# A change to a kernel

A Trainium2 kernel in Tile for eight cores. Each change is traced through the code before it is run; then its result is given, and at the end why.

## The inputs

From the reference program:

~~~python
kernel_name = 'mk_prb_d2_jaxref_r8_2960ca'
~~~

The reference program's inputs, by name, type and shape, before any split over the cores:

~~~text
L0_attn_hidden_states: bfloat16 [8, 256, 512]
L0_attn_qkv_w: bfloat16 [12288, 512]
L0_attn_out_w: bfloat16 [512, 4096]
L0_attn_gate_w: bfloat16 [4096, 512]
L0_attn_norm_w: bfloat16 [4096]
L0_ffn_router_w: bfloat16 [512, 16]
L0_ffn_router_b: bfloat16 [16]
L0_ffn_router_bias: bfloat16 [16]
L0_ffn_ew1: bfloat16 [16, 512, 128]
L0_ffn_eb1: bfloat16 [16, 128]
L0_ffn_ew2: bfloat16 [16, 512, 128]
L0_ffn_eb2: bfloat16 [16, 128]
L0_ffn_ew3: bfloat16 [16, 128, 512]
L0_ffn_eb3: bfloat16 [16, 512]
L0_ffn_sw1: bfloat16 [512, 256]
L0_ffn_sb1: bfloat16 [256]
L0_ffn_sw2: bfloat16 [512, 256]
L0_ffn_sb2: bfloat16 [256]
L0_ffn_sw3: bfloat16 [256, 512]
L0_ffn_sb3: bfloat16 [512]
L1_attn_Wqkv: bfloat16 [512, 384]
L1_attn_bqkv: bfloat16 [384]
L1_attn_Wo: bfloat16 [128, 512]
L1_attn_bo: bfloat16 [512]
L1_ffn_A: bfloat16 [64, 16, 512]
L1_ffn_B: bfloat16 [64, 512, 16]
L1_ffn_Wr: bfloat16 [64, 512]
~~~

## The kernel

This version passes the check below.

~~~python
import numpy as np
import ml_dtypes
import concourse.bass as bass
from concourse import mybir
from concourse.masks import make_identity
from concourse.libnrt import PhysicalAddress, get_dma_mask_from_physical, logical_to_physical_core_id
BF = mybir.dt.bfloat16
F32 = mybir.dt.float32
AF = mybir.ActivationFunctionType
ALU = mybir.AluOpType
AX = mybir.AxisListType
RG = [list(range(8))]
ALL = ("core_a", "core_b", "hbm")
NE = 16
def input_shard_spec():
    return {
        "L0_attn_qkv_w": (ALL, None),
        "L0_attn_out_w": (None, ALL),
        "L0_attn_gate_w": (ALL, None),
        "L0_attn_norm_w": (ALL,),
        "L1_ffn_A": (None, ALL, None),
    }
def _decay_table():
    heads, block_layers = 32, 32
    base = 1.0 / 2.0 ** (8.0 / heads)
    factor = 1.0 - 1 / (block_layers - 1 + 1e-05) + 1e-05
    slope = base ** (np.arange(heads, dtype=np.float64) + 1.0) * factor
    j = np.arange(128)[:, None]
    i = np.arange(128)[None, :]
    d0 = np.where(i >= j, np.exp(-slope[:, None, None] * np.maximum(i - j, 0)), 0.0)
    d1 = np.exp(-slope[:, None, None] * (128 + i - j))
    t = np.stack([d0, d1], axis=1)
    t = t.reshape(8, 4, 2, 128, 128).transpose(0, 3, 1, 2, 4)
    return np.ascontiguousarray(t).astype(ml_dtypes.bfloat16)
def _slot_table():
    t = np.zeros((16, 33), np.float32)
    t[:, 0:16] = np.arange(16)[:, None] < np.arange(16)[None, :]
    t[:, 16:32] = np.arange(16)[None, :]
    t[:, 32] = np.arange(16)
    return t.astype(ml_dtypes.bfloat16)
def kernel(tc, ins, outs):
    nc = tc.nc
    V, S, G, T, SY = nc.vector, nc.scalar, nc.gpsimd, nc.tensor, nc.sync
    x = ins["L0_attn_hidden_states"]
    out = outs[0]
    stab_d = nc.inline_tensor(_slot_table(), name="slot_tab")
    decay = nc.inline_tensor(_decay_table(), name="decay_tab")
    from contextlib import ExitStack
    with ExitStack() as es:
        P = lambda name, bufs=1: es.enter_context(tc.sbuf_pool(name=name, bufs=bufs))
        cst = P("cst")
        sb = P("sb")
        wk = P("wk", 2)
        wexp = P("wexp", 3)
        ps = es.enter_context(tc.psum_pool(name="ps", bufs=3))
        def pj():
            return ps.tile([128, 512], F32, name="pj", tag="pj", bufs=3)
        def pjT():
            return ps.tile([128, 1024], BF, name="pjT", tag="pj", bufs=3)
        xo = sb.tile([128, 2, 512], BF, name="xo")
        wnat = sb.tile([128, 12, 512], BF, name="wnat", tag="u16")
        qw = ins["L0_attn_qkv_w"].rearrange("(m p) d -> p m d", p=128)
        xl = sb.tile([128, 4, 512], BF, name="xl", tag="w3a")
        xTl = sb.tile([128, 4, 4, 128], BF, name="xTl", tag="hga")
        qw3 = qw.rearrange("p (h w) d -> p h w d", w=3)
        wn3 = wnat[:].rearrange("p (h w) d -> p h w d", w=3)
        for b in range(2):
            SY.dma_start(out=xl[:, b, :], in_=x[b, 0:128, :])
        SY.dma_start(out=wn3[:, :, 2, :], in_=qw3[:, :, 2, :])
        for b in range(2, 4):
            SY.dma_start(out=xl[:, b, :], in_=x[b, 0:128, :])
        for h in range(4):
            SY.dma_start(out=wn3[:, h, 0:2, :], in_=qw3[:, h, 0:2, :])
        pid = nc.sync.partition_id()
        SY.dma_start(out=xo[:], in_=x[bass.ds(pid, 1)].rearrange("o (t p) d -> (o p) t d", t=2))
        ident = cst.tile([128, 128], BF, name="ident")
        make_identity(nc, ident[:])
        ones1 = cst.tile([128, 1], BF, name="ones1")
        V.memset(ones1[:], 1.0)
        onesb = cst.tile([16, 16], BF, name="onesb")
        V.memset(onesb[:], 1.0)
        mhalf = cst.tile([128, 1], F32, name="mhalf")
        V.memset(mhalf[:], -0.5)
        er = [sb.tile([128, 2, 8, 258], BF, name=f"er{t}") for t in range(2)]
        kv1 = sb.tile([128, 4, 4, 512], BF, name="kv1")
        rcv0 = sb.tile([128, 2, 8, 258], BF, name="rcv0")
        aT = sb.tile([128, 8, 4, 128], BF, name="aT")
        every = [er[t][:].rearrange("p z r f -> p (z r f)")[:, 0:4096].rearrange("p (r k i) -> p r k i", r=8, k=4) for t in range(2)]
        rcv = [rcv0, er[0]]
        allo = [kv1[:, 2 * t:2 * t + 2].rearrange("p a b d -> p (a b) d") for t in range(2)]
        cc = es.enter_context(tc.collective(replica_groups=RG, shared_outs=[er[0][:], er[1][:], rcv0[:], kv1[:], aT[:]], sems=10))
        def layernorm(src, dst):
            ln_apply(src, dst, *ln_stats(src))
        def ln_stats(src):
            st = wk.tile([128, 6], F32, name="lnst", tag="lnst")
            V.bn_stats(st[:], src)
            return ln_tail(st[:])
        def ln_apply(src, dst, mv, rs):
            V.tensor_scalar(dst, src, mv[:, 0:1], rs[:], op0=ALU.subtract, op1=ALU.mult)
        def ln_tail(st, eps=True):
            mv = wk.tile([128, 2], F32, name="lnmv", tag="lnmv")
            rs = wk.tile([128, 1], F32, name="lnrs", tag="lnrs")
            V.bn_aggr(mv[:], st)
            if eps:
                V.tensor_scalar(mv[:, 1:2], mv[:, 1:2], 1e-5, None, op0=ALU.add)
            G.tensor_tensor(rs[:], mv[:, 1:2], mhalf[:], op=ALU.pow)
            return mv, rs
        xn = [sb.tile([128, 512], BF, name=f"xn{t}", tag=f"xn{t}") for t in range(2)]
        xnT = sb.tile([128, 2, 4, 128], BF, name="xnT")
        incs = []
        def gather_half(t):
            pt = pjT()
            for k in range(4):
                T.transpose(pt[:, k * 128:(k + 1) * 128], xn[t][:, k::4], ident[:])
            V.tensor_copy(xnT[:, t].rearrange("p k i -> p (k i)"), pt[:, 0:512])
            incs.append(cc.remote_dma_broadcast_einops(
                every[t].rearrange("p r k i -> p r (k i)"), xnT[:, t].rearrange("p k i -> p (k i)"),
                remote_sem=cc.sems[t], repeat="R P F -> S P R F"))
        man = tc.manual_schedule(engines={mybir.EngineType.PE, mybir.EngineType.DVE, mybir.EngineType.Activation})
        man.__enter__()
        S.preload_act_table(AF.Silu)
        warm = ps.tile([128, 512], F32, name="at", tag="at", bufs=1)
        def busy(n):
            for _ in range(n):
                T.matmul(warm[:, 0:128], lhsT=ident[:], rhs=ident[:], start=True, stop=True)
        busy(32)
        stats = [ln_stats(xl[:, b, :]) for b in range(2)]
        def xap(b):
            ln_apply(xl[:, b, :], xl[:, b, :], *stats[b])
        def xtr(b):
            pt = ps.tile([128, 1024], BF, name="scT", tag="sc", bufs=2)
            for k in range(4):
                T.transpose(pt[:, k * 128:(k + 1) * 128], xl[:, b, k::4], ident[:])
            S.copy(xTl[:, b].rearrange("p k i -> p (k i)"), pt[:, 0:512])
        gnat = sb.tile([128, 4, 512], BF, name="gnat", tag="gnat")
        SY.dma_start(out=gnat[:], in_=ins["L0_attn_gate_w"].rearrange("(m p) d -> p m d", p=128))
        mask = sb.tile([128, 4, 2, 128], BF, name="mask")
        SY.dma_start(out=mask[:], in_=decay[bass.ds(pid, 1)].rearrange("o j h k i -> (o j) h k i"))
        onat = sb.tile([128, 4, 512], BF, name="onat", tag="onat")
        SY.dma_start(out=onat[:], in_=ins["L0_attn_out_w"].rearrange("(m p) d -> p m d", p=128))
        rwt = sb.tile([128, 4, 16], BF, name="rwt")
        SY.dma_start(out=rwt[:], in_=ins["L0_ffn_router_w"].rearrange("(p k) e -> p k e", k=4))
        rbb = sb.tile([128, 2, 16], BF, name="rbb")
        SY.dma_start(out=rbb[:, 0, :], in_=ins["L0_ffn_router_b"].rearrange("(o e) -> o e", o=1).broadcast_to([128, 16]))
        SY.dma_start(out=rbb[:, 1, :], in_=ins["L0_ffn_router_bias"].rearrange("(o e) -> o e", o=1).broadcast_to([128, 16]))
        rows = sb.tile([16, 128], BF, name="rows")
        V.memset(rows[:], 0.0)
        SY.dma_start(out=rows[0:4, :], in_=ins["L0_attn_norm_w"].rearrange("(a b) -> a b", b=128))
        SY.dma_start(out=rows[4:6, :], in_=ins["L0_ffn_sb1"].rearrange("(a b) -> a b", b=128))
        SY.dma_start(out=rows[6:8, :], in_=ins["L0_ffn_sb2"].rearrange("(a b) -> a b", b=128))
        SY.dma_start(out=rows[8:11, :], in_=ins["L1_attn_bqkv"].rearrange("(a b) -> a b", b=128))
        stab = sb.tile([16, 33], BF, name="stab")
        SY.dma_start(out=stab[:], in_=stab_d[:, :])
        eb12 = sb.tile([16, 2, 128], BF, name="eb12")
        SY.dma_start(out=eb12[:, 0, :], in_=ins["L0_ffn_eb1"][:, :])
        SY.dma_start(out=eb12[:, 1, :], in_=ins["L0_ffn_eb2"][:, :])
        sw12 = sb.tile([128, 2, 4, 256], BF, name="sw12", tag="sw12")
        SY.dma_start(out=sw12[:, 0], in_=ins["L0_ffn_sw1"].rearrange("(p k) e -> p k e", k=4))
        SY.dma_start(out=sw12[:, 1], in_=ins["L0_ffn_sw2"].rearrange("(p k) e -> p k e", k=4))
        sw3 = sb.tile([128, 2, 512], BF, name="sw3")
        SY.dma_start(out=sw3[:], in_=ins["L0_ffn_sw3"].rearrange("(c p) e -> p c e", p=128))
        eb3 = sb.tile([16, 512], BF, name="eb3")
        SY.dma_start(out=eb3[:], in_=ins["L0_ffn_eb3"][:, :])
        brow = sb.tile([128, 2, 512], BF, name="brow")
        SY.dma_start(out=brow[:, 0, :], in_=ins["L0_ffn_sb3"].rearrange("(o e) -> o e", o=1).broadcast_to([128, 512]))
        SY.dma_start(out=brow[:, 1, :], in_=ins["L1_attn_bo"].rearrange("(o e) -> o e", o=1).broadcast_to([128, 512]))
        wqk = sb.tile([128, 8, 4, 128], BF, name="wqk")
        wv = sb.tile([128, 4, 4, 128], BF, name="wv")
        wg = sb.tile([128, 4, 4, 128], BF, name="wg")
        wo = sb.tile([128, 4, 512], BF, name="wo")
        cols = cst.tile([128, 16], F32, name="cols")
        nws = cst.tile([128, 4], F32, name="nws")
        qb = cst.tile([128, 1], F32, name="qb")
        scl = 1.0 / np.sqrt(128.0)
        eng = [0]
        def evac(o, i):
            eng[0] ^= 1
            if eng[0]:
                S.copy(o, i)
            else:
                V.tensor_copy(o, i)
        def qk_w(h, e):
            pt = pjT()
            for c in range(2):
                for k in range(4):
                    T.transpose(pt[:, (c * 4 + k) * 128:(c * 4 + k + 1) * 128], wnat[:, 3 * h + c, k::4], ident[:])
            (V.tensor_copy if e is V else S.copy)(wqk[:, 2 * h:2 * h + 2].rearrange("p a k o -> p (a k o)"), pt[:])
        def v_w(kk):
            pt = pjT()
            for k in range(2):
                for h in range(4):
                    T.transpose(pt[:, (k * 4 + h) * 128:(k * 4 + h + 1) * 128], wnat[:, 3 * h + 2, 2 * kk + k::4], ident[:])
            (V.tensor_copy if kk else S.copy)(wv[:, 2 * kk:2 * kk + 2].rearrange("p k h o -> p (k h o)"), pt[:])
        def other_weights():
            for hh in range(2):
                pt = pjT()
                for c in range(2):
                    for k in range(4):
                        T.transpose(pt[:, (c * 4 + k) * 128:(c * 4 + k + 1) * 128], gnat[:, hh * 2 + c, k::4], ident[:])
                evac(wg[:, 2 * hh:2 * hh + 2].rearrange("p a k o -> p (a k o)"), pt[:])
                yield
            pt = pjT()
            T.transpose(pt[:, 0:16], rows[:], ident[0:16, 0:16])
            V.tensor_copy(cols[:], pt[:, 0:16])
            V.tensor_scalar(nws[:], cols[:, 0:4], 0.5, None, op0=ALU.mult)
            V.tensor_scalar(qb[:], cols[:, 8:9], float(scl), None, op0=ALU.mult)
            for h in range(4):
                pt = pjT()
                for m in range(4):
                    T.transpose(pt[:, m * 128:(m + 1) * 128], onat[:, m, h * 128:(h + 1) * 128], ident[:])
                V.tensor_scalar(wo[:, h, :], pt[:, 0:512], nws[:, h:h + 1], None, op0=ALU.mult)
                yield
        kT = [[sb.tile([128, 4, 512], BF, name=f"kT{c}")[:] for c in range(2)], [kv1[:, c] for c in range(2)]]
        vt = [[sb.tile([128, 4, 512], BF, name=f"vt{c}")[:] for c in range(2)], [kv1[:, 2 + c] for c in range(2)]]
        snd = [None, None]
        def proj_steps(p, c, st):
            xT = xTl[:] if (p, c) == (0, 0) else every[p][:, 4 * c:4 * c + 4]
            rhs = [xT[:, :, k, :] for k in range(4)]
            qT = wk.tile([128, 4, 512], BF, name="qT", tag="qT")
            gs = wk.tile([128, 4, 512], BF, name="gs", tag="gs")
            st["q"], st["g"] = qT, gs
            def vstep(b):
                pv = pj()
                for k in range(4):
                    T.matmul(pv[:], lhsT=xT[:, b, k, :], rhs=wv[:, k].rearrange("p h o -> p (h o)"),
                             start=(k == 0), stop=(k == 3))
                S.activation(vt[p][c][:, b, :], pv[:], AF.Silu)
            def qstep(h, w):
                pq = pj()
                for k in range(4):
                    T.matmul(pq[:], lhsT=wqk[:, 2 * h + w, k, :], rhs=rhs[k], start=(k == 0), stop=(k == 3))
                S.activation((qT if w == 0 else kT[p][c])[:, h, :], pq[:], AF.Silu)
            def gstep(h):
                pg = pj()
                for k in range(4):
                    T.matmul(pg[:], lhsT=wg[:, h, k, :], rhs=rhs[k], start=(k == 0), stop=(k == 3))
                S.activation(gs[:, h, :], pg[:], AF.Tanh, scale=0.5)
            vs = [(vstep, b) for b in range(4)]
            hs = [[(qstep, h, 0), (qstep, h, 1), (gstep, h)] for h in range(4)]
            if (p, c) == (0, 0):
                order = vs + hs[0][:2] + hs[1][:2] + hs[2][:2] + [hs[0][2], hs[1][2]] + hs[3][:2] + [hs[2][2], hs[3][2]]
            else:
                order = vs + hs[0] + hs[1] + hs[2] + hs[3]
            for f, *a in order:
                f(*a)
                yield
        def att_steps(p, c, st):
            if c == 0:
                snd[p] = sb.tile([128, 2, 8, 258], BF, name=f"snd{p}", tag="snd")
                V.memset(snd[p][:, 1, :, 256:258], 0.0)
            qT, gs = st["q"], st["g"]
            gd_t = wk.tile([128, 4, 512], BF, name="gated", tag="gated", bufs=1)
            last, pos = (p, c) == (1, 1), []
            pss = ps.tile([128, 512], F32, name="op", tag="op", bufs=2)
            def ssq(h, sq):
                for b in range(4):
                    T.matmul(pss[:, b * 4 + h:b * 4 + h + 1], lhsT=sq[:, b * 128:(b + 1) * 128], rhs=ones1[:],
                             start=True, stop=True)
            def part(z, b):
                return pos[2 * z + b // 2][:, (b % 2) * 256:(b % 2) * 256 + 256]
            def proj_out(heads, zs=range(2)):
                for z in zs:
                    for b in range(4):
                        for hh in heads:
                            T.matmul(part(z, b), lhsT=gd_t[:, hh, b * 128:(b + 1) * 128], rhs=wo[:, hh, z * 256:(z + 1) * 256],
                                     start=(hh == 0 and b % 2 == 0), stop=(hh == 3 and b % 2 == 1))
            late = None
            for h in range(4):
                sms = []
                for jc in range(p + 1):
                    psc = ps.tile([128, 512], F32, name="sc", tag="sc", bufs=2)
                    for b in range(4):
                        T.matmul(psc[:, b * 128:(b + 1) * 128], lhsT=kT[jc][c][:, h, b * 128:(b + 1) * 128],
                                 rhs=qT[:, h, b * 128:(b + 1) * 128], start=True, stop=True)
                    sm_t = wk.tile([128, 4, 128], BF, name="smt", tag=f"smt{jc}", bufs=2)
                    mk = mask[:, h, p - jc, :].rearrange("p (o i) -> p o i", o=1).broadcast_to([128, 4, 128])
                    V.tensor_tensor(sm_t[:], psc[:].rearrange("p (b i) -> p b i", b=4), mk, op=ALU.mult)
                    sms.append(sm_t)
                yield
                if last and h == 3:
                    for i in range(4):
                        pos.append(ps.tile([128, 512], F32, name="op", tag="op", bufs=2) if i == 0 else pj())
                    proj_out(range(2))
                pat = ps.tile([128, 512], F32, name="at", tag="at", bufs=1)
                for b in range(4):
                    for jc in range(p + 1):
                        T.matmul(pat[:, b * 128:(b + 1) * 128], lhsT=vt[jc][c][:, b, h * 128:(h + 1) * 128],
                                 rhs=sms[jc][:, b, :], start=(jc == 0), stop=(jc == p))
                V.scalar_tensor_tensor(gd_t[:, h, :], gs[:, h, :], 1.0, pat[:], op0=ALU.add, op1=ALU.mult)
                sq = wk.tile([128, 512], BF, name="sq", tag="sq")
                S.activation(sq[:], pat[:], AF.Square)
                if late is not None:
                    ssq(h - 1, late)
                late = sq
                if last and h == 3:
                    proj_out([2])
                yield
            if last:
                proj_out([3], [0])
            ssq(3, late)
            sst = wk.tile([128, 4, 1], F32, name="sst", tag="sst")
            V.tensor_reduce(sst[:].rearrange("p b o -> p (b o)"), pss[:, 0:16].rearrange("p (b h) -> p b h", h=4),
                            axis=AX.X, op=ALU.add)
            hi = snd[p][:, 0, 4 * c:4 * c + 4, 256:257]
            V.tensor_copy(hi, sst[:])
            V.tensor_tensor(snd[p][:, 0, 4 * c:4 * c + 4, 257:258], sst[:], hi, op=ALU.subtract)
            if last:
                for z in range(2):
                    if z == 1:
                        proj_out([3], [1])
                    for i in range(2):
                        (V.tensor_copy if z and i == 0 else S.copy)(snd[p][:, z, 4 * c + 2 * i:4 * c + 2 * i + 2, 0:256],
                                                         pos[2 * z + i][:].rearrange("p (b f) -> p b f", b=2))
                    send(1, z)
                    yield
                return
            for b in range(4):
                po = ps.tile([128, 512], F32, name="op", tag="op", bufs=2)
                for h in range(4):
                    T.matmul(po[:], lhsT=gd_t[:, h, b * 128:(b + 1) * 128], rhs=wo[:, h, :], start=(h == 0), stop=(h == 3))
                S.copy(snd[p][:, :, 4 * c + b, 0:256], po[:].rearrange("p (z f) -> p z f", z=2))
                yield
        sent = []
        def send(p, z):
            sent.append(cc.remote_dma_broadcast_einops(rcv[p][:, z], snd[p][:, z], remote_sem=cc.sems[2 + p * (1 + z)],
                                                       rearrange="R P S F -> S P R F"))
        def weave(*gens):
            live = list(gens)
            while live:
                for g in list(live):
                    for _ in range(g[1]):
                        try:
                            next(g[0])
                        except StopIteration:
                            live.remove(g)
                            break
        def chain(*gens):
            for g in gens:
                yield from g
        gT = sb.tile([16, 2, 128], BF, name="gT")
        selb = sb.tile([16, 16], BF, name="selb")
        idi = sb.tile([1, 17], mybir.dt.int32, name="idi")
        bsl = sb.tile([128, 32], F32, name="bsl")
        def router_steps():
            pr = pj()
            for t in range(2):
                for k in range(4):
                    T.matmul(pr[:, t * 16:(t + 1) * 16], lhsT=xnT[:, t, k, :], rhs=rwt[:, k, :], start=(k == 0), stop=(k == 3))
            yield
            rt = lambda n, *d, dt=F32: wk.tile([128, 2, *d], dt, name=n, tag=n, bufs=1)
            lg, ex, sc, sel, gt = rt("lg", 16), rt("ex", 16), rt("scr", 16), rt("sel", 16), rt("gt", 16, dt=BF)
            mx, sm, rsm = rt("mx"), rt("sm"), rt("rsm")
            gm, g8, s8, pen = rt("gm", 8), rt("g8", 8), rt("s8", 8), rt("pen", 4)
            V.tensor_tensor(lg[:], pr[:, 0:32].rearrange("p (t e) -> p t e", t=2),
                            rbb[:, 0, :].rearrange("p (o e) -> p o e", o=1).broadcast_to([128, 2, 16]), op=ALU.add)
            V.tensor_reduce(mx[:], lg[:], axis=AX.X, op=ALU.max, negate=True)
            for t in range(2):
                S.activation(ex[:, t, :], lg[:, t, :], AF.Exp, bias=mx[:, t:t + 1], accum_out=sm[:, t:t + 1])
            yield
            V.reciprocal(rsm[:], sm[:])
            for t in range(2):
                V.scalar_tensor_tensor(sc[:, t, :], ex[:, t, :], rsm[:, t:t + 1], rbb[:, 1, :], op0=ALU.mult, op1=ALU.add)
            V.memset(gm[:, :, 4:8], -3e38)
            V.tensor_reduce(gm[:, :, 0:4], sc[:].rearrange("p t (g e) -> p t g e", g=4), axis=AX.X, op=ALU.max)
            for t in range(2):
                V.max(g8[:, t, :], gm[:, t, :])
            for t in range(2):
                V.tensor_scalar(pen[:, t, :], gm[:, t, 0:4], g8[:, t, 1:2], -3e38, op0=ALU.is_lt, op1=ALU.mult)
            yield
            for t in range(2):
                V.tensor_tensor(sel[:, t, :].rearrange("p (g e) -> p g e", g=4), sc[:, t, :].rearrange("p (g e) -> p g e", g=4),
                                pen[:, t, :].rearrange("p (g o) -> p g o", o=1).broadcast_to([128, 4, 4]), op=ALU.add)
            for t in range(2):
                V.max(s8[:, t, :], sel[:, t, :])
            for t in range(2):
                V.scalar_tensor_tensor(gt[:, t, :], sel[:, t, :], s8[:, t, 1:2], sc[:, t, :], op0=ALU.is_ge, op1=ALU.mult)
            yield
            yield
            pt = pjT()
            for t in range(2):
                T.transpose(pt[0:16, t * 128:(t + 1) * 128], gt[:, t, :], ident[:])
            V.tensor_copy(gT[:].rearrange("e t i -> e (t i)"), pt[0:16, 0:256])
            gTf = gT[:].rearrange("e t i -> e (t i)")
            nz = wk.tile([16, 256], BF, name="nz", tag="nz", bufs=1)
            cnt = wk.tile([16, 1], F32, name="cnt", tag="cnt", bufs=1)
            V.tensor_scalar(nz[:], gTf, 0.0, None, op0=ALU.not_equal, op1=ALU.add, accum_out=cnt[:])
            flag = wk.tile([16, 1], BF, name="flag", tag="flag", bufs=1)
            V.tensor_scalar(flag[:], cnt[:], 0.5, None, op0=ALU.is_gt)
            yield
            pm = pj()
            T.matmul(pm[0:16, 0:1], lhsT=stab[:, 0:16], rhs=flag[:], start=True, stop=True)
            T.matmul(pm[0:16, 1:2], lhsT=onesb[:], rhs=flag[:], start=True, stop=True)
            pms = wk.tile([16, 2], F32, name="pms", tag="pms", bufs=1)
            V.tensor_copy(pms[:], pm[0:16, 0:2])
            dd = wk.tile([16, 3], F32, name="dd", tag="dd", bufs=1)
            V.scalar_tensor_tensor(dd[:, 0:1], pms[:, 0:1], -2.0, pms[:, 1:2], op0=ALU.mult, op1=ALU.add)
            V.tensor_tensor(dd[:, 1:2], dd[:, 0:1], stab[:, 32:33], op=ALU.add)
            V.scalar_tensor_tensor(dd[:, 2:3], flag[:], 0.5, dd[:, 1:2], op0=ALU.is_lt, op1=ALU.mult)
            pos = wk.tile([16, 1], F32, name="pos", tag="pos", bufs=1)
            V.tensor_tensor(pos[:], dd[:, 2:3], pms[:, 0:1], op=ALU.add)
            V.tensor_scalar(selb[:], stab[:, 16:32], pos[:], None, op0=ALU.is_equal)
            yield
            pm = pj()
            T.matmul(pm[0:1, 0:16], lhsT=stab[:, 32:33], rhs=selb[:], start=True, stop=True)
            T.matmul(pm[0:1, 16:17], lhsT=flag[:], rhs=onesb[:, 0:1], start=True, stop=True)
            V.tensor_copy(idi[:], pm[0:1, 0:17])
            yield
            pm = pj()
            for w in range(2):
                T.matmul(pm[:, w * 16:(w + 1) * 16], lhsT=eb12[:, w, :], rhs=selb[:], start=True, stop=True)
            V.tensor_copy(bsl[:], pm[:, 0:32])
        base = [sb.tile([128, 512], F32, name=f"base{t}") for t in range(2)]
        for t in range(2):
            G.tensor_tensor(base[t][:], xo[:, t, :], brow[:, 0, :], op=ALU.add)
        NS = 6
        H = {}
        why = "slot order is a permutation of 0..15"
        def up(i, s, L, b1, b2):
            ph = pj()
            for w in range(2):
                for k in range(4):
                    T.matmul(ph[:, w * 256:(w + 1) * 256], lhsT=L(w, k), rhs=xnT[:, :, k, :], start=(k == 0), stop=(k == 3))
            s1 = wk.tile([128, 256], BF, name="s1", tag="s1", bufs=2)
            S.activation(s1[:], ph[:, 0:256], AF.Silu, bias=b1)
            if s is not None:
                pg = ps.tile([128, 512], F32, name="sc", tag="sc", bufs=2)
                T.matmul(pg[:, 0:256], lhsT=selb[:, s:s + 1].broadcast_to([16, 128]), rhs=gT[:].rearrange("e t i -> e (t i)"),
                         start=True, stop=True)
                s1g = wk.tile([128, 256], BF, name="s1g", tag="s1g", bufs=2)
                V.tensor_tensor(s1g[:], s1[:], pg[:, 0:256], op=ALU.mult)
            else:
                s1g = s1
            V.scalar_tensor_tensor(H["hga"][:, i, :], ph[:, 256:512], b2, s1g[:], op0=ALU.add, op1=ALU.mult)
        def routed_up(i, s):
            e = nc.values_load(idi[0:1, s:s + 1], engines=[mybir.EngineType.SP], min_val=0, max_val=15,
                               skip_runtime_bounds_check_because=why)
            w12 = wexp.tile([128, 2, 4, 128], BF, name="w12", tag="w12")
            SY.dma_start(out=w12[:, 0], in_=ins["L0_ffn_ew1"][bass.ds(e, 1)].rearrange("o (p k) i -> (o p) k i", k=4))
            SY.dma_start(out=w12[:, 1], in_=ins["L0_ffn_ew2"][bass.ds(e, 1)].rearrange("o (p k) i -> (o p) k i", k=4))
            SY.dma_start(out=H["w3a"][:, i, :], in_=ins["L0_ffn_ew3"][bass.ds(e, 1)].rearrange("o p i -> (o p) i"))
            up(i, s, lambda w, k: w12[:, w, k, :], bsl[:, s:s + 1], bsl[:, 16 + s:17 + s])
        def more(lo, hi):
            for s in range(lo, hi):
                routed_up(s - lo, s)
            for t in range(2):
                py = pj()
                for i in range(hi - lo):
                    T.matmul(py[:], lhsT=H["hga"][:, i, t * 128:(t + 1) * 128], rhs=H["w3a"][:, i, :], start=(i == 0), stop=(i == hi - lo - 1))
                V.tensor_tensor(base[t][:], py[:], base[t][:], op=ALU.add)
        def shared_steps():
            for c in range(2):
                up(NS + c, None, lambda w, k: sw12[:, w, k, c * 128:(c + 1) * 128], cols[:, 4 + c:5 + c], cols[:, 6 + c:7 + c])
                yield
        def expert_steps():
            for s in range(NS):
                routed_up(s, s)
                yield
            for t in range(2):
                py = pj()
                for c in range(2):
                    T.matmul(py[:], lhsT=H["hga"][:, NS + c, t * 128:(t + 1) * 128], rhs=sw3[:, c, :], start=(c == 0), stop=False)
                T.matmul(py[:], lhsT=gT[:, t, :], rhs=eb3[:], start=False, stop=False)
                for s in range(NS):
                    T.matmul(py[:], lhsT=H["hga"][:, s, t * 128:(t + 1) * 128], rhs=H["w3a"][:, s, :], start=False, stop=(s == NS - 1))
                V.tensor_tensor(base[t][:], py[:], base[t][:], op=ALU.add)
                yield
        def rare_experts():
            nact = nc.values_load(idi[0:1, 16:17], min_val=0, max_val=16, skip_runtime_bounds_check_because="a count of 16 flags")
            with tc.If(nact > NS):
                more(NS, NS + 2)
                with tc.If(nact > NS + 2):
                    more(NS + 2, NS + 6)
                    more(NS + 6, NE)
        L1 = {}
        def a_gather():
            an = wk.tile([128, 512], BF, name="an", tag="an", bufs=1)
            for z in range(2):
                SY.dma_start(out=an[z * 64:(z + 1) * 64, :], in_=ins["L1_ffn_A"][:, z, :])
            aown = wk.tile([128, 512], BF, name="aown", tag="aown", bufs=1)
            pt = pjT()
            for k in range(4):
                T.transpose(pt[:, k * 128:(k + 1) * 128], an[:, k * 128:(k + 1) * 128], ident[:])
            evac(aown[:], pt[:, 0:512])
            inc = cc.remote_dma_broadcast_einops(aT[:].rearrange("p r k i -> p r (k i)"), aown[:],
                                                 remote_sem=cc.sems[9], repeat="R P F -> S P R F")
            cc.wait_inc(cc.sems[9], inc, acquire=[aT[:]])
            yield
        def l1_weights():
            w1o = sb.tile([128, 2048], BF, name="w1o", tag="sw12")
            L1["wq"] = w1o[:, 0:1536].rearrange("p (k e) -> p k e", k=4)
            L1["wo"] = w1o[:, 1536:2048]
            SY.dma_start(out=L1["wq"], in_=ins["L1_attn_Wqkv"].rearrange("(k p) e -> p k e", k=4))
            SY.dma_start(out=L1["wo"], in_=ins["L1_attn_Wo"][:, :])
            wrn = sb.tile([64, 512], BF, name="wrn", tag="xn0")
            SY.dma_start(out=wrn[:], in_=ins["L1_ffn_Wr"][:, :])
            bsb = sb.tile([128, 8192], BF, name="bsb", tag="u16")
            bn = ins["L1_ffn_B"].rearrange("k d r -> k (d r)")
            SY.dma_start(out=bsb[0:64, :], in_=bn)
            SY.dma_start(out=bsb[64:128, 0:8191], in_=bn[:, 1:8192])
            L1["bv"] = bsb[:].rearrange("p (d r) -> p d r", r=16)
            wrT = sb.tile([128, 4, 64], BF, name="wrT")
            L1["wr"] = wrT
            pt = pjT()
            for k in range(4):
                T.transpose(pt[:, k * 64:(k + 1) * 64], wrn[:, k * 128:(k + 1) * 128], ident[0:64, 0:64])
            evac(wrT[:].rearrange("p k o -> p (k o)"), pt[:, 0:256])
            yield
        q1 = sb.tile([128, 256], BF, name="q1")
        k1 = sb.tile([128, 256], BF, name="k1")
        vp = sb.tile([128, 2, 512], BF, name="vp")
        xT1 = [None, None]
        gTT1 = [None, None]
        def l1_front(t):
            pas = []
            def sum_half(z):
                pa = pj()
                for r in range(8):
                    T.matmul(pa[:, 0:256], lhsT=ident[:], rhs=rcv[t][:, z, r, 0:256], start=(r == 0), stop=(r == 7))
                pas.append(pa[:, 0:256])
            if t == 0:
                sm = sb.tile([128, 512], F32, name="xsum")
                smv = sm[:].rearrange("p (z f) -> p z f", z=2)
                G.tensor_tensor(smv, rcv[0][:, :, 0, 0:256], rcv[0][:, :, 1, 0:256], op=ALU.add)
                for r in range(2, 8):
                    G.tensor_tensor(smv, smv, rcv[0][:, :, r, 0:256], op=ALU.add)
                pas = [sm[:, 0:256], sm[:, 256:512]]
            else:
                sum_half(0)
            ss = wk.tile([128, 1], F32, name="ss", tag="ss")
            V.tensor_reduce(ss[:], rcv[t][:, 0, :, 256:258], axis=AX.XY, op=ALU.add)
            rr = wk.tile([128, 1], F32, name="rr", tag="rr")
            V.tensor_scalar(ss[:], ss[:], 1.0 / 4096, 1e-5, op0=ALU.mult, op1=ALU.add)
            G.tensor_tensor(rr[:], ss[:], mhalf[:], op=ALU.pow)
            yield
            if t == 1:
                sum_half(1)
                yield
            st = wk.tile([128, 2, 6], F32, name="lnst2", tag="lnst2")
            for z in range(2):
                bz = base[t][:, z * 256:(z + 1) * 256]
                V.scalar_tensor_tensor(bz, pas[z], rr[:], bz, op0=ALU.mult, op1=ALU.add)
                V.bn_stats(st[:, z, :], bz)
                if z == 0:
                    V.tensor_scalar(st[:, 0, 2:3], st[:, 0, 2:3], 512 * 1e-5, None, op0=ALU.add)
                    yield
            xn1 = wk.tile([128, 512], BF, name="xn1", tag="xn1")
            mv, rs = ln_tail(st[:], False)
            xT = wk.tile([128, 4, 128], BF, name="xT", tag="xT")
            xT1[t] = xT
            for z in range(2):
                V.tensor_scalar(xn1[:, z * 256:(z + 1) * 256], base[t][:, z * 256:(z + 1) * 256], mv[:, 0:1], rs[:],
                                op0=ALU.subtract, op1=ALU.mult)
            G.tensor_tensor(base[t][:], base[t][:], brow[:, 1, :], op=ALU.add)
            yield
            for z in range(2):
                pt = pjT()
                for k in range(2):
                    kk = 2 * z + k
                    T.transpose(pt[:, k * 128:(k + 1) * 128], xn1[:, kk * 128:(kk + 1) * 128], ident[:])
                (S.copy if z == 0 else V.tensor_copy)(xT[:, 2 * z:2 * z + 2].rearrange("p k i -> p (k i)"), pt[:, 0:256])
                yield
        def l1_router(t):
            xT = xT1[t]
            pr = ps.tile([128, 512], F32, name="at", tag="at", bufs=1)
            for k in range(4):
                T.matmul(pr[:, 0:64], lhsT=xT[:, k, :], rhs=L1["wr"][:, k, :], start=(k == 0), stop=(k == 3))
            yield
            scs = pr[:, 0:64]
            m1 = wk.tile([128, 8], F32, name="m1", tag="m1")
            m2 = wk.tile([128, 8], F32, name="m2", tag="m2")
            tmp = wk.tile([128, 64], F32, name="tmp64", tag="tmp64")
            V.max(m1[:], scs)
            nm = wk.tile([128, 1], F32, name="nm", tag="nm")
            V.tensor_scalar(nm[:], m1[:, 0:1], -1.0, None, op0=ALU.mult)
            yield
            ee = wk.tile([128, 64], F32, name="ee", tag="ee")
            S.activation(ee[:], scs, AF.Exp, bias=nm[:])
            yield
            V.match_replace(tmp[:], m1[:], scs, -3e38)
            V.max(m2[:], tmp[:])
            yield
            em = wk.tile([128, 64], F32, name="em", tag="em")
            sg = wk.tile([128, 1], F32, name="sg", tag="sg")
            V.scalar_tensor_tensor(em[:], scs, m2[:, 7:8], ee[:], op0=ALU.is_ge, op1=ALU.mult, accum_out=sg[:])
            yield
            rg = wk.tile([128, 1], F32, name="rg", tag="rg")
            V.reciprocal(rg[:], sg[:])
            g2 = wk.tile([128, 2, 64], BF, name="g2", tag="g2")
            V.tensor_scalar(g2[:], em[:].rearrange("p (o e) -> p o e", o=1).broadcast_to([128, 2, 64]), rg[:], 2.0,
                            op0=ALU.mult, op1=ALU.mult)
            yield
            ptg = ps.tile([128, 1024], BF, name="atT", tag="at", bufs=1)
            T.transpose(ptg[:, 0:128], g2[:].rearrange("p a b -> p (a b)"), ident[:])
            yield
            gTT = wk.tile([128, 128], BF, name="gTT", tag="gTT")
            gTT1[t] = gTT
            V.tensor_copy(gTT[:], ptg[:, 0:128])
            yield
        def l1_proj(t, ps_, w):
            for k in range(4):
                T.matmul(ps_, lhsT=L1["wq"][:, k, w * 128:(w + 1) * 128], rhs=xT1[t][:, k, :], start=(k == 0), stop=(k == 3))
        def sct():
            return ps.tile([128, 512], F32, name="sc", tag="sc", bufs=2)
        def l1_k(t):
            pk = sct()
            l1_proj(t, pk[:, 0:128], 1)
            yield
            S.activation(k1[:, t * 128:(t + 1) * 128], pk[:, 0:128], AF.Identity, bias=cols[:, 9:10])
            yield
        def l1_v(t):
            pq = pj()
            l1_proj(t, pq[:, 0:128], 2)
            yield
            vT = wk.tile([128, 128], BF, name="vT", tag="vT")
            S.activation(vT[:], pq[:, 0:128], AF.Identity, bias=cols[:, 10:11])
            yield
            pv = opt("pv")
            T.matmul(pv[:], lhsT=vT[:], rhs=L1["wo"], start=True, stop=True)
            yield
            S.copy(vp[:, t, :], pv[:])
            yield
        def l1_q(t):
            pq = sct()
            l1_proj(t, pq[:, 0:128], 0)
            yield
            S.activation(q1[:, t * 128:(t + 1) * 128], pq[:, 0:128], AF.Identity, bias=qb[:], scale=float(scl))
            yield
        hg1 = [None, None]
        def l1_lora_up(t):
            hg = wk.tile([128, 8, 128], BF, name="hg", tag="hg", bufs=1)
            hg1[t] = hg
            for rb in range(2):
                ph = pj()
                for r in range(4):
                    for k in range(4):
                        T.matmul(ph[:, r * 128:(r + 1) * 128], lhsT=aT[:, rb * 4 + r, k, :], rhs=xT1[t][:, k, :],
                                 start=(k == 0), stop=(k == 3))
                    yield
                S.copy(hg[:, rb * 4:rb * 4 + 4, :].rearrange("p r i -> p (r i)"), ph[:])
                yield
        def l1_lora_gate(t):
            for rb in range(2):
                V.tensor_tensor(hg1[t][:, rb * 4:rb * 4 + 4, :], hg1[t][:, rb * 4:rb * 4 + 4, :],
                                gTT1[t][:].rearrange("p (o i) -> p o i", o=1).broadcast_to([128, 4, 128]), op=ALU.mult)
                yield
        def l1_lora_down(t, pf, lo, hi, r0=0, r1=8, last=True):
            for r in range(r0, r1):
                T.matmul(pf[:, 0:hi - lo], lhsT=hg1[t][:, r, :], rhs=L1["bv"][:, lo:hi, 2 * r], start=(r == 0), stop=(last and r == 7))
        rs1 = [None, None]
        def l1_att(t):
            pS = sct()
            T.matmul(pS[:, 0:256], lhsT=q1[:, t * 128:(t + 1) * 128], rhs=k1[:], start=True, stop=True)
            yield
            nm = wk.tile([128, 1], F32, name="nm1", tag="nm1")
            V.tensor_reduce(nm[:], pS[:, 0:256], axis=AX.X, op=ALU.max, negate=True)
            yield
            pe = wk.tile([128, 256], BF, name="pe", tag="pe")
            sm = wk.tile([128, 1], F32, name="sm1", tag="sm1")
            S.activation(pe[:], pS[:, 0:256], AF.Exp, bias=nm[:], accum_out=sm[:])
            yield
            rs = wk.tile([128, 1], F32, name="rs1", tag="rs1")
            rs1[t] = rs
            V.reciprocal(rs[:], sm[:])
            if t == 1:
                V.tensor_scalar(pe[:], pe[:], rs[:], None, op0=ALU.mult)
            yield
            pt = pjT()
            for j in range(2):
                T.transpose(pt[:, j * 128:(j + 1) * 128], pe[:, j * 128:(j + 1) * 128], ident[:])
            yield
            pT = wk.tile([128, 2, 128], BF, name="pT", tag="pT")
            pT1[t] = pT
            V.tensor_copy(pT[:].rearrange("p j i -> p (j i)"), pt[:, 0:256])
            yield
        pT1 = [None, None]
        oap = out.rearrange("b (t p) d -> t p b d", t=2)
        def l1_pv(t, pw, lo, hi, first):
            for j in range(2):
                T.matmul(pw[:, 0:hi - lo], lhsT=pT1[t][:, j, :], rhs=vp[:, j, lo:hi], start=(first and j == 0), stop=(j == 1))
        obf = [sb.tile([128, 512], BF, name=f"obf{t}") for t in range(2)]
        def finish(t, pw, lo, hi, sem):
            if t == 0:
                V.scalar_tensor_tensor(obf[t][:, lo:hi], pw[:, 0:hi - lo], rs1[t][:], base[t][:, lo:hi], op0=ALU.mult, op1=ALU.add)
            else:
                V.tensor_tensor(obf[t][:, lo:hi], pw[:, 0:hi - lo], base[t][:, lo:hi], op=ALU.add)
            for arm in tc.SwitchCoreId([mybir.EngineType.Pool, mybir.EngineType.SP]):
                me = arm.logical % 8
                phys = [logical_to_physical_core_id(arm.logical - me + r, arm.node_id_4) for r in range(8)]
                masks = [get_dma_mask_from_physical(q, phys[0]) for q in phys]
                pa = PhysicalAddress.from_phys(phys[0], node_id=arm.node_id_4)
                if me == 0:
                    G.tensor_copy(allo[t][:, 0, lo:hi], obf[t][:, lo:hi])
                    cc.wait_inc(sem, sum(bin(m).count("1") for m in masks[1:]), acquire=[allo[t][:, 1:8, lo:hi]])
                    SY.dma_start(out=oap[t][:, :, lo:hi], in_=allo[t][:, :, lo:hi])
                else:
                    cc.remote_dma(allo[t][:, me, lo:hi], obf[t][:, lo:hi], remote_sem=sem, pid=pa.pnc, routing_id=arm.pa.rid,
                                  dma_engine_mask=masks[me])
        def opt(name):
            return ps.tile([128, 512], F32, name="op", tag="op", bufs=2)
        sts = {(p, c): {} for p in range(2) for c in range(2)}
        pr_ = lambda p, c: proj_steps(p, c, sts[p, c])
        at_ = lambda p, c: att_steps(p, c, sts[p, c])
        chunks = [(0, 0), (0, 1), (1, 0), (1, 1)]
        ow = other_weights()
        pg = pr_(0, 0)
        run = lambda g, k: [next(g, None) for _ in range(k)]
        xap(0)
        stats.append(ln_stats(xl[:, 2, :]))
        v_w(0)
        xtr(0)
        xap(1)
        v_w(1)
        xtr(1)
        busy(12)
        stats.append(ln_stats(xl[:, 3, :]))
        xap(2)
        run(pg, 1)
        xtr(2)
        run(pg, 1)
        xap(3)
        qk_w(0, V)
        xtr(3)
        run(pg, 1)
        qk_w(1, V)
        own = [ln_stats(xo[:, t, :]) for t in range(2)]
        run(pg, 3)
        qk_w(2, V)
        for t in range(2):
            ln_apply(xo[:, t, :], xn[t][:], *own[t])
        run(pg, 1)
        gather_half(0)
        cc.wait_inc(cc.sems[0], incs[0], acquire=[er[0][:]])
        run(pg, 1)
        gather_half(1)
        cc.wait_inc(cc.sems[1], incs[1], acquire=[er[1][:]])
        qk_w(3, S)
        run(pg, 2)
        run(ow, 2)
        run(pg, 2)
        man.__exit__(None, None, None)
        prev = at_(0, 0)
        for _ in range(4):
            run(pg, 1)
            run(ow, 1)
            run(prev, 2 if _ % 2 == 0 else 1)
        weave((ow, 1))
        sides = [None, chain(router_steps(), shared_steps(), a_gather()), expert_steps(),
                 chain(l1_weights(), l1_front(0), l1_k(0), l1_v(0), l1_q(0))]
        H["hga"] = sb.tile([128, NS + 2, 256], BF, name="hga", tag="hga")
        H["w3a"] = sb.tile([128, NS, 512], BF, name="w3a", tag="w3a")
        for n in range(1, 4):
            p, c = chunks[n]
            pg, side = pr_(p, c), sides[n]
            if n == 3:
                rare_experts()
            for i in range(7):
                run(pg, 1)
                run(side, 1)
                run(prev, 1)
            weave((prev, 1))
            if n == 2:
                send(0, 0)
                send(0, 1)
                cc.wait_inc(cc.sems[2], sent[0] + sent[1], acquire=[rcv0[:]])
            prev = at_(p, c)
            for h in range(3):
                run(pg, 1)
                run(side, 1)
                run(prev, 1)
                run(pg, 1)
                run(side, 1)
                run(pg, 1)
                run(side, 1)
                run(prev, 1)
            weave((side, 1))
        with tc.manual_schedule(engines={mybir.EngineType.PE, mybir.EngineType.Activation, mybir.EngineType.DVE}):
            dm = wk.tile([1, 1], F32, name="dm", tag="dm", bufs=1)
            S.activation(dm[:], sts[1, 1]["g"][0:1, 3, 0:1], AF.Exp)
            weave((prev, 1))
            for z in range(2):
                cc.wait_inc(cc.sems[3 + z], sent[2 + z], acquire=[er[0][:, z]])
            router, lora, front, gate = l1_router(0), l1_lora_up(0), l1_front(1), l1_lora_gate(0)
            run(router, 4)
            run(lora, 10)
            run(router, 4)
            run(front, 1)
            run(gate, 2)
            run(front, 2)
            pf0 = opt("pf0")
            l1_lora_down(0, pf0, 0, 512)
            run(front, 1)
            def base0(z):
                bz = base[0][:, z * 256:(z + 1) * 256]
                V.tensor_tensor(bz, pf0[:, z * 256:(z + 1) * 256], bz, op=ALU.add)
            base0(0)
            weave((front, 1))
            base0(1)
            router, kk, vv, qq, lora, gate = l1_router(1), l1_k(1), l1_v(1), l1_q(1), l1_lora_up(1), l1_lora_gate(1)
            a0, a1 = l1_att(0), l1_att(1)
            for g in (kk, router, qq, vv, kk, router, qq, vv, a0, a1, router, a0, a0, router, vv, lora, lora, vv, router,
                      a0, a0, a0, lora, lora, lora, router, a1, a1):
                run(g, 1)
            pw0 = [opt("pw0") for _ in range(2)]
            l1_pv(0, pw0[0], 0, 256, True)
            finish(0, pw0[0], 0, 256, cc.sems[5])
            for g in (router, lora, lora, router, gate):
                run(g, 1)
            l1_pv(0, pw0[1], 256, 512, True)
            run(lora, 3)
            run(a1, 1)
            finish(0, pw0[1], 256, 512, cc.sems[6])
            run(gate, 1)
            pw1 = [opt("pw1"), ps.tile([128, 512], F32, name="at", tag="at", bufs=1)]
            for z in range(2):
                l1_lora_down(1, pw1[z], z * 256, (z + 1) * 256, 0, 4)
            run(a1, 2)
            for z in range(2):
                lo, hi = z * 256, (z + 1) * 256
                l1_lora_down(1, pw1[z], lo, hi, 4, 8, last=False)
                l1_pv(1, pw1[z], lo, hi, False)
                finish(1, pw1[z], lo, hi, cc.sems[7 + z])
~~~

## The check

Each version is built for the chip and then run in the instruction-level simulator with its race detector on. The run must end, and the outputs must be finite and agree with the reference within bounds. A version can fail by a data race, a semaphore race, a deadlock, NaN or inf, wrong values, a read of memory that it has not written, or a refusal by the build. The simulator fills memory that was never written with NaN and refuses most reads of bytes that still belong to an earlier tile. Tile gives a tile its slot at its first write; tiles of one tag take their slots in the order in which the code first writes them, while other ready work may be reordered; a deadlock over slots is found when the kernel is built.

## Change 1, to the kernel above

~~~diff
--- before.py
+++ after.py
@@ -123,7 +123,7 @@
         def busy(n):
             for _ in range(n):
                 T.matmul(warm[:, 0:128], lhsT=ident[:], rhs=ident[:], start=True, stop=True)
-        busy(32)
+        busy(26)
         stats = [ln_stats(xl[:, b, :]) for b in range(2)]
         def xap(b):
             ln_apply(xl[:, b, :], xl[:, b, :], *stats[b])
@@ -298,19 +298,15 @@
             if last:
                 proj_out([3], [0])
             ssq(3, late)
-            sst = wk.tile([128, 4, 1], F32, name="sst", tag="sst")
-            V.tensor_reduce(sst[:].rearrange("p b o -> p (b o)"), pss[:, 0:16].rearrange("p (b h) -> p b h", h=4),
-                            axis=AX.X, op=ALU.add)
-            hi = snd[p][:, 0, 4 * c:4 * c + 4, 256:257]
-            V.tensor_copy(hi, sst[:])
-            V.tensor_tensor(snd[p][:, 0, 4 * c:4 * c + 4, 257:258], sst[:], hi, op=ALU.subtract)
+            V.tensor_reduce(snd[p][:, 0, 4 * c:4 * c + 4, 256:258].bitcast(F32).rearrange("p b o -> p (b o)"),
+                            pss[:, 0:16].rearrange("p (b h) -> p b h", h=4), axis=AX.X, op=ALU.add)
             if last:
                 for z in range(2):
                     if z == 1:
                         proj_out([3], [1])
-                    for i in range(2):
-                        (V.tensor_copy if z and i == 0 else S.copy)(snd[p][:, z, 4 * c + 2 * i:4 * c + 2 * i + 2, 0:256],
-                                                         pos[2 * z + i][:].rearrange("p (b f) -> p b f", b=2))
+                    for f, i, b0, b1 in ((S.copy, 0, 0, 2), (S.copy, 1, 0, 1), (V.tensor_copy, 1, 1, 2)):
+                        f(snd[p][:, z, 4 * c + 2 * i + b0:4 * c + 2 * i + b1, 0:256],
+                          pos[2 * z + i][:].rearrange("p (b f) -> p b f", b=2)[:, b0:b1])
                     send(1, z)
                     yield
                 return
@@ -337,7 +333,10 @@
         def chain(*gens):
             for g in gens:
                 yield from g
+        NS = 6
         gT = sb.tile([16, 2, 128], BF, name="gT")
+        gsel_d = nc.dram_tensor("gsel_d", [NS, 256], BF)
+        gbc = sb.tile([128, NS, 256], BF, name="gbc")
         selb = sb.tile([16, 16], BF, name="selb")
         idi = sb.tile([1, 17], mybir.dt.int32, name="idi")
         bsl = sb.tile([128, 32], F32, name="bsl")
@@ -406,13 +405,18 @@
             V.tensor_copy(idi[:], pm[0:1, 0:17])
             yield
             pm = pj()
+            T.matmul(pm[0:16, 256:512], lhsT=selb[:], rhs=gT[:].rearrange("e t i -> e (t i)"), start=True, stop=True)
+            gsel = wk.tile([16, 256], BF, name="gsel", tag="nz", bufs=1)
+            V.tensor_copy(gsel[:], pm[0:16, 256:512])
+            SY.dma_start(out=gsel_d[:, :], in_=gsel[0:NS, :])
+            SY.dma_start(out=gbc[:].rearrange("p s t -> p (s t)"),
+                         in_=gsel_d.rearrange("s t -> (s t)").rearrange("(o f) -> o f", o=1).broadcast_to([128, NS * 256]))
             for w in range(2):
                 T.matmul(pm[:, w * 16:(w + 1) * 16], lhsT=eb12[:, w, :], rhs=selb[:], start=True, stop=True)
             V.tensor_copy(bsl[:], pm[:, 0:32])
         base = [sb.tile([128, 512], F32, name=f"base{t}") for t in range(2)]
         for t in range(2):
             G.tensor_tensor(base[t][:], xo[:, t, :], brow[:, 0, :], op=ALU.add)
-        NS = 6
         H = {}
         why = "slot order is a permutation of 0..15"
         def up(i, s, L, b1, b2):
@@ -422,7 +426,10 @@
                     T.matmul(ph[:, w * 256:(w + 1) * 256], lhsT=L(w, k), rhs=xnT[:, :, k, :], start=(k == 0), stop=(k == 3))
             s1 = wk.tile([128, 256], BF, name="s1", tag="s1", bufs=2)
             S.activation(s1[:], ph[:, 0:256], AF.Silu, bias=b1)
-            if s is not None:
+            if s is not None and s < NS:
+                s1g = wk.tile([128, 256], BF, name="s1g", tag="s1g", bufs=2)
+                V.tensor_tensor(s1g[:], s1[:], gbc[:, s, :], op=ALU.mult)
+            elif s is not None:
                 pg = ps.tile([128, 512], F32, name="sc", tag="sc", bufs=2)
                 T.matmul(pg[:, 0:256], lhsT=selb[:, s:s + 1].broadcast_to([16, 128]), rhs=gT[:].rearrange("e t i -> e (t i)"),
                          start=True, stop=True)
@@ -473,15 +480,14 @@
                     more(NS + 6, NE)
         L1 = {}
         def a_gather():
-            an = wk.tile([128, 512], BF, name="an", tag="an", bufs=1)
+            an, aown = vp[:, 0, :], vp[:, 1, :]
             for z in range(2):
                 SY.dma_start(out=an[z * 64:(z + 1) * 64, :], in_=ins["L1_ffn_A"][:, z, :])
-            aown = wk.tile([128, 512], BF, name="aown", tag="aown", bufs=1)
             pt = pjT()
             for k in range(4):
                 T.transpose(pt[:, k * 128:(k + 1) * 128], an[:, k * 128:(k + 1) * 128], ident[:])
-            evac(aown[:], pt[:, 0:512])
-            inc = cc.remote_dma_broadcast_einops(aT[:].rearrange("p r k i -> p r (k i)"), aown[:],
+            evac(aown, pt[:, 0:512])
+            inc = cc.remote_dma_broadcast_einops(aT[:].rearrange("p r k i -> p r (k i)"), aown,
                                                  remote_sem=cc.sems[9], repeat="R P F -> S P R F")
             cc.wait_inc(cc.sems[9], inc, acquire=[aT[:]])
             yield
@@ -527,7 +533,7 @@
             else:
                 sum_half(0)
             ss = wk.tile([128, 1], F32, name="ss", tag="ss")
-            V.tensor_reduce(ss[:], rcv[t][:, 0, :, 256:258], axis=AX.XY, op=ALU.add)
+            V.tensor_reduce(ss[:], rcv[t][:, 0, :, 256:258].bitcast(F32).rearrange("p r o -> p (r o)"), axis=AX.X, op=ALU.add)
             rr = wk.tile([128, 1], F32, name="rr", tag="rr")
             V.tensor_scalar(ss[:], ss[:], 1.0 / 4096, 1e-5, op0=ALU.mult, op1=ALU.add)
             G.tensor_tensor(rr[:], ss[:], mhalf[:], op=ALU.pow)
@@ -803,10 +809,10 @@
             pw0 = [opt("pw0") for _ in range(2)]
             l1_pv(0, pw0[0], 0, 256, True)
             finish(0, pw0[0], 0, 256, cc.sems[5])
-            for g in (router, lora, lora, router, gate):
+            for g in (router, lora, lora, router, gate, lora, lora):
                 run(g, 1)
             l1_pv(0, pw0[1], 256, 512, True)
-            run(lora, 3)
+            run(lora, 1)
             run(a1, 1)
             finish(0, pw0[1], 256, 512, cc.sems[6])
             run(gate, 1)
~~~

### Trace

1. The hunks in order.
 - `busy(32)` becomes `busy(26)`: fewer warm-up matmuls into `warm`.
 - `att_steps`: `sst`, `hi` and the residual go; one `V.tensor_reduce` writes columns 256:258 of `snd` bitcast to F32.
 - The last evacuation becomes three copies per z.
 - `NS = 6` moves up; `gsel_d` (DRAM, [6,256]) and `gbc` ([128,6,256] BF) are new.
 - `router_steps` gains a matmul into `pm[0:16, 256:512]`, a copy to `gsel` (tag `nz`) and two SP DMAs.
 - `up` reads `gbc` for s < 6.
 - `a_gather` uses `vp` in place of `an` and `aown`.
 - `l1_front` reads F32 statistics.
 - The `lora` steps of the tail are redistributed.

2. `busy(26)`: every matmul has start=True and its result is never read. No hand-written wait counts them. `warm` is still first written before the later `at` tiles, so the ring order stands.

3. Are the bitcast bytes aligned? A `snd` row is 258 BF = 516 bytes and columns 256:258 start at byte 512. Row r of z=0 starts at 516r+512, a multiple of 4. The F32 steps are 129 per row and 2064 per partition, all whole. The output is [128,4], matching the reduced `pss` view [128,4,4]. The Trainium skill's SBUF page asks for a start at a multiple of the element size, which holds.

4. Can `"p b o -> p (b o)"` merge a strided b with o of size 1? The flattened step is 129. The passing code merges a size-1 dim whose step does not chain: `x[bass.ds(pid, 1)].rearrange("o (t p) d -> (o p) t d", t=2)`, where o steps 256 rows and p covers 128. That is the size-1 case on the outer side, and here it is inner. A small builder risk remains.

5. Does the reader agree with the writer? `rcv[t][:, 0, :, 256:258].bitcast(F32)` is [128,8,1], flattened to [128,8] and reduced over X to `ss` [128,1]. It sums eight F32 values, where hi+lo pairs were summed before. The remote copy has BF on both sides and no cast, so the bytes arrive intact. The z=1 columns stay zero by the `V.memset`. The `ident` matmuls and the GpSimd adds read only 0:256, so no F32 half is taken as BF by compute. A low half can look like a BF NaN while it is copied; nothing printed shows whether a DMA is inspected for that. No arithmetic treats it as BF.

6. Removed block: `hi` and `sst` had only Tile's own dependencies, so no hand-written wait is left over. For c=0 and c=1, rows 0:4 and 4:8 of z=0 are written, and `send` of either half comes after both.

7. Evacuation, z=0, c=1: ScalarE takes `pos[0]` into rows 4:6, ScalarE takes `pos[1]` b 0:1 into row 6, VectorE takes b 1:2 into row 7. For z=1 the same with `pos[2]` and `pos[3]`. Rows 4..7 are covered once each. Two engines read the bank of `pos[1]`; the Trainium skill's PSUM page says that even two reads on one bank and quadrant collide. Both go through one Tile tensor, and Tile serializes same-bank accesses of two engines. PE meanwhile writes `pos[2]` and `pos[3]`, other banks. The only cost is time.

8. Router matmul: lhsT `selb` [16,16], rhs `gT` [16,256], output [16,256] F32 in columns 256:512, bytes 1024..2047 of one bank. Row s holds the gate of the expert in slot s, as the old `pg` did. The later `pm[:, w*16...]` matmuls have start=True and clear bits but not data, and nothing accumulates. The read into `gsel` and the PE write to the same bank are serialized by Tile.

9. Tag `nz`, one slot of 512 bytes: `nz` is an output only, `gsel` has the same shape and is first written after it. `nz` has no later reader, so its slot frees. No cycle.

10. Is `gbc` loaded from written DRAM bytes? `SY.dma_start(out=gsel_d[:, :], in_=gsel[0:NS, :])` writes 6×256, and the next SP DMA reads all 1536 elements broadcast over 128 partitions. The Trainium skill's DMA page says that one queue does not order a read after an earlier write; the semaphore is needed. Tile must therefore record accesses of `gsel_d`, which comes from `nc.dram_tensor` and not a pool. Tile claims every semaphore and tracks RAW per instruction, but the printed lines contain no other DRAM tensor written and then read. This is the main possible race, and it is not settled by the code.

11. `gbc[:, s, :]` for s = 0, 3, 5 reads elements 0:256, 768:1024, 1280:1536, all filled. The router ends in side 1 and the experts run in side 2. Values are BF gates times a one-hot, exact, so `s1g` is unchanged. For s ≥ 6 the old path stays, and s = None falls to `else`.

12. Space, bytes per partition after the change, padded to 32. cst: 480. sb: large activations and exchange tiles through `onat` 92352, tables through `eb12` 1056, `sw12`..`brow` 9216, weights 20480, `kT`/`vt` 16384, `snd` 8256, `gT` 512, `gbc` 3072, small 256, `base` 4096, L1 tiles 7680: 163360. wk: 42496. wexp: 6144. The sum is 212480 against about 212,800. Before, it was 211520 (minus 3072, plus 2048 for `an` and `aown`, plus 64 for `sst`). It fits by about 300 bytes, provided no unprinted helper takes more.

13. `vp` reuse: `an` is written by two DMAs on partitions 0:64 and 64:128, transposed, then `aown` goes out by remote DMA. Later `S.copy(vp[:, t, :], pv[:])` overwrites both halves. Half 0 waits for the transposes, half 1 for the send's local read. Tile sees the same tile `vp`. A send source is already recycled elsewhere: `snd[0]` and `snd[1]` share tag `snd` in a one-slot pool, and `V.memset(snd[p]...)` must wait for `send(0, z)`. That closes the suspicion. `l1_pv` reads only after both copies.

14. `lora` count: 5 in the long list, then 4, then 1, which is 10, as before (5+2+3). Step 5 fills `hg` 0:4 before the first gate, and step 10 fills 4:8 before the second. `gTT` is set by an unchanged router count. The pj ring takes `ph` before the transposes of `a1`, and each is evacuated in order. No deadlock.

15. Weighing: no fault is certain. The riskiest access is the `gbc` load from `gsel_d`, whose ordering rests on Tile tracking DRAM accesses; a race is the first alternative. The margin of about 300 bytes and the bitcast merge come next as build refusals. The arithmetic is equivalent or finer, so the forecast is a pass, with `vp` and PSUM sharing closed by Tile's dependencies.

Verdict before the run: it passes the check (chance of passing: 70 in 100).

### Result

The version produced NaN or inf.

~~~text
concourse.bass_interp.WorkerFailure: Worker process crashed during simulation: 1 (exit code 1), 2 (exit code 1), 3 (exit code 1), 4 (exit code 1), 6 (exit code 1), 7 (exit code 1), 8 (exit code 1)
Worker 1 raised bass_rust.NonfiniteError: snd0_506 has 1 nan elements, 0.0030281007751937986%
(The other workers' errors are in this exception's `raised`, and on stderr.)
~~~

## Trying a fix

Step 5 left this open: a low half that looks like a BF NaN while it is copied. Worker 1's `snd0_506` has 1 NaN in 0.0030281%, so 1 of 33024 = 128 × 258, one receiver's row of `snd[0][:, z]`. Only columns 256:258 of z=0 hold bitcast F32 words. The writer must store BF numbers and the reader sum both.

~~~diff
--- before.py
+++ after.py
@@ -299,6 +299,10 @@
                 proj_out([3], [0])
             ssq(3, late)
-            V.tensor_reduce(snd[p][:, 0, 4 * c:4 * c + 4, 256:258].bitcast(F32).rearrange("p b o -> p (b o)"),
-                            pss[:, 0:16].rearrange("p (b h) -> p b h", h=4), axis=AX.X, op=ALU.add)
+            sst = wk.tile([128, 4, 1], F32, name="sst", tag="sst")
+            V.tensor_reduce(sst[:].rearrange("p b o -> p (b o)"), pss[:, 0:16].rearrange("p (b h) -> p b h", h=4),
+                            axis=AX.X, op=ALU.add)
+            hi = snd[p][:, 0, 4 * c:4 * c + 4, 256:257]
+            V.tensor_copy(hi, sst[:])
+            V.tensor_tensor(snd[p][:, 0, 4 * c:4 * c + 4, 257:258], sst[:], hi, op=ALU.subtract)
             if last:
                 for z in range(2):
@@ -534,5 +538,5 @@
                 sum_half(0)
             ss = wk.tile([128, 1], F32, name="ss", tag="ss")
-            V.tensor_reduce(ss[:], rcv[t][:, 0, :, 256:258].bitcast(F32).rearrange("p r o -> p (r o)"), axis=AX.X, op=ALU.add)
+            V.tensor_reduce(ss[:], rcv[t][:, 0, :, 256:258], axis=AX.XY, op=ALU.add)
             rr = wk.tile([128, 1], F32, name="rr", tag="rr")
             V.tensor_scalar(ss[:], ss[:], 1.0 / 4096, 1e-5, op0=ALU.mult, op1=ALU.add)
~~~

Both columns now hold finite BF values, a rounded sum and its residual, so no bit pattern sent can be a NaN, and the reader adds all 16 numbers in F32. `sst` takes 64 bytes over two buffers, which lifts the total of step 12 from 212480 to 212544, under about 212,800. The crash may have hidden a fault in the `gsel_d` round trip or in the reuse of `vp`; that is the main remaining risk. Chance of passing: 82 in 100.

The patched version passed the check.

The run confirms that BF heads and remainders pass, with the `gsel_d` load, the `vp` reuse and the three-copy evacuation kept; it tests these only together, and the patched version was not run on a chip. The patch takes the refused bit patterns out at the writer, changes the reader to match, and adds no wait. What it removes is a pattern that this check refuses, not a fault that a chip would meet. It gives up the F32 packing of the statistics, and `sst` and two VectorE instructions per call return. No other printed line packs F32 into a BF tile.

## Why change 1 failed

The deciding rule is the checker's: it judges a tile's elements in the dtype of the access, here BF, even where they are only moved. The message shows this, since no arithmetic reads those columns as BF. A low half reads as NaN when its bits 7 to 14 are all ones and its low seven bits are not all zero, about one pattern in 256.

Before the change, `V.tensor_copy(hi, sst[:])` and the `ALU.subtract` line rounded to BF on the write, so every column held a finite BF number.

On a chip only the checker objects: the DMA has the same dtype on both sides, so it copies bytes, and the only arithmetic reader takes them as F32 (not run).

The trace in hindsight. Step 5 went wrong. It saw the fact, "A low half can look like a BF NaN while it is copied", and then let it go with "nothing printed shows whether a DMA is inspected for that" and "No arithmetic treats it as BF". A count would have shown how much hung on that open question: 128 partitions × 8 rows give 1024 F32 values per `p` on each core, each with about 1 chance in 256 of a NaN low half, so several are expected on every core. If the send is inspected at all, the version fails.

Step 15 then left this risk out of its ranking and put the `gsel_d` load first. The patched version keeps that load and the `vp` reuse, and with `sst` back it takes 64 bytes more than step 12 summed, yet it passes, so none of them fails this check. Step 4's worry about the bitcast merge did not come true either: the failing version was built and reached the simulator.

To carry over. When a change packs F32 bits into a bf16 tile through a bitcast, list every access that still sees the tile as bf16, DMAs included, and estimate how many low halves have an all-ones exponent; about 1 in 256 reads as NaN to a checker of finite values.
